# A change to a kernel

A Trainium2 kernel in raw Bass. Each change is traced through the code before it is run; then its result is given, and at the end why.

## The inputs

From the reference program:

~~~python
kernel_name = 'mk_decoder_postln_d1_seqx_r4_51a430'
~~~

The reference program's inputs, by name, type and shape:

~~~text
x: float32 [4, 1024, 256]
ctx_1024: float32 [4, 154, 256]
L0_attn_W_in: float32 [1024, 256]
L0_attn_conv_w: float32 [512, 1, 4]
L0_attn_conv_b: float32 [512]
L0_attn_W_x: float32 [33, 512]
L0_attn_A_log: float32 [512, 16]
L0_attn_D_param: float32 [512]
L0_attn_W_dt: float32 [512, 1]
L0_attn_b_dt: float32 [512]
L0_attn_W_out: float32 [256, 512]
L0_xattn_Wq: float32 [256, 16, 16]
L0_xattn_Wk: float32 [256, 16, 16]
L0_xattn_Wv: float32 [256, 16, 16]
L0_xattn_bq: float32 [16, 16]
L0_xattn_bk: float32 [16, 16]
L0_xattn_bv: float32 [16, 16]
L0_xattn_Wo: float32 [16, 16, 256]
L0_xattn_bo: float32 [256]
L0_ffn_gate_W: float32 [256, 4]
L0_ffn_gate_b: float32 [4]
L0_ffn_W1: float32 [4, 256, 256]
L0_ffn_b1: float32 [4, 256]
L0_ffn_g1: float32 [4, 256]
L0_ffn_be1: float32 [4, 256]
L0_ffn_W2: float32 [4, 256, 256]
L0_ffn_b2: float32 [4, 256]
L0_ffn_g2: float32 [4, 256]
L0_ffn_be2: float32 [4, 256]
~~~

## The kernel

This version passes the check below. Parts that the changes do not touch are left out, as marked.

~~~python
import concourse.bass as bass
from concourse import mybir
from contextlib import ExitStack
import numpy as np
F32 = mybir.dt.float32
BF16 = mybir.dt.bfloat16
ALU = mybir.AluOpType
ACT = mybir.ActivationFunctionType
AX = mybir.AxisListType
P = 128
BATCH, L, DM = 4, 1024, 256
DI, NS, TAPS = 512, 16, 4
CT = DI // P
KT = DM // P
HALF = 512
TT = L // P
TC = 256
HALO = TAPS - 1
CPB = L // TC
NCH = BATCH * CPB
CTT = TC // P
PARTS = 3
BC = 2 * NS
# ... lines 24 to 26 left out
MASKS = 96
PAR_COLS = 98
NL = L // HALF
NH, HD, S = 16, 16, 154
BLK = 32
HG = P // BLK
G = NH // HG
SM = P
SR = S - SM
E = 4
TG = 4
def mamba_block(nc, x, xT, w_in, cw, w_x, w_out, par, ident_sb, ident, sel_bc, sel_p, c_dram, x1, ahead, s_ahead):
    with ExitStack() as ctx:
        def sb(name, shape, dt=F32):
            return ctx.enter_context(nc.sbuf_tensor(name, shape, dt))
        def sem(name):
            return ctx.enter_context(nc.semaphore(name))
# ... lines 44 to 56 left out
        gate = sb("gate", [P, 2, CTT, DI])
# ... lines 58 to 73 left out
        stats = sb("stats", [P, CTT, 6])
        mean = sb("mean", [P, CTT])
        var = sb("var", [P, CTT])
        lnv = sb("lnv", [P, CTT])
        rstd = sb("rstd", [P, CTT])
# ... lines 79 to 83 left out
        def bank(name, n=1):
            return ctx.enter_context(nc.psum_tensor(name, [P, n * HALF], F32))
# ... lines 86 to 108 left out
        s_gate = sem("s_gate")
        s_proj = sem("s_proj")
# ... lines 111 to 124 left out
        s_sum = sem("s_sum")
# ... lines 126 to 128 left out
        s_out = sem("s_out")
        s_r = sem("s_r")
        s_st = sem("s_st")
        s_mv = sem("s_mv")
        s_nw = sem("s_nw")
        s_ln = sem("s_ln")
        s_norm = sem("s_norm")
        def at(i, per, more=0):
# ... lines 137 to 146 left out
        def tokens(i, more=0, count=TC):
# ... lines 148 to 178 left out
            def turn(i, prepare, finish, settle):
                k = shift(i, 1)
                if i[0] is not None or i[1] + 2 < NCH:
                    sp.wait_ge(s_in, at(i, 4, 4))
                    load_xT(shift(i, 2))
                if prepare:
                    load_c(k)
                if settle:
                    store_x1(shift(i, -2))
                    sp.wait_ge(s_x1[i[1] % 2], loads(shift(i, -2)))
                    load_res(i)
# ... lines 190 to 398 left out
            def normalise(k):
                act.wait_ge(s_nw, at(k, 7, 7))
                for t in range(CTT):
                    tile = res[:, k[1] % 2, t, :]
                    nc.scalar.activation(tile, tile, ACT.Identity, scale=rstd[:, t:t + 1],
                                         bias=shift_sb[:, t:t + 1]).then_inc(s_norm, 1)
            def guess(k):
                act.wait_ge(s_nw, at(k, 7, 1))
                nc.scalar.activation(lnv[:, :], var[:, :], ACT.Ln).then_inc(s_ln, 1)
                act.wait_ge(s_ln, at(k, 2, 1))
                nc.scalar.activation(rstd[:, :], lnv[:, :], ACT.Exp, scale=-0.5).then_inc(s_ln, 1)
# ... lines 410 to 500 left out
            def newton(k):
                pool.wait_ge(s_ln, at(k, 2, 2))
                nc.gpsimd.tensor_tensor(newt[:, :], rstd[:, :], rstd[:, :], ALU.mult).then_inc(s_nw, 1)
                pool.wait_ge(s_nw, at(k, 7, 2))
                nc.gpsimd.tensor_tensor(newt[:, :], newt[:, :], var[:, :], ALU.mult).then_inc(s_nw, 1)
                pool.wait_ge(s_nw, at(k, 7, 3))
                nc.gpsimd.tensor_tensor(newt[:, :], newt[:, :], half, ALU.mult).then_inc(s_nw, 1)
                pool.wait_ge(s_nw, at(k, 7, 4))
                nc.gpsimd.tensor_tensor(newt[:, :], one_half, newt[:, :], ALU.subtract).then_inc(s_nw, 1)
                pool.wait_ge(s_nw, at(k, 7, 5))
                nc.gpsimd.tensor_tensor(rstd[:, :], rstd[:, :], newt[:, :], ALU.mult).then_inc(s_nw, 1)
                pool.wait_ge(s_nw, at(k, 7, 6))
                nc.gpsimd.tensor_tensor(shift_sb[:, :], mean[:, :], rstd[:, :], ALU.mult).then_inc(s_nw, 1)
# ... lines 514 to 597 left out
            def turn(i, prepare, finish, settle):
                last, old = shift(i, -1), shift(i, -2)
                work = []
                if finish:
                    work += [(4 * 2 + 1, lambda: take_y(last))]
                if settle:
                    work += [(4 * 0 + 3, lambda: moments(old, 0)), (4 * 1 + 3, lambda: moments(old, 1))]
                def between(place):
                    for p, what in work:
                        if p == place:
                            what()
                for n in range(NS):
                    step(i, n, prepare, between)
# ... lines 611 to 629 left out
def attn_ffn_block(nc, x1, ctxT, ident_sb, w, ahead, s_ahead, g2, be2, bias_rows, before, out):
    U = G * NL
    NT = TT // TG
    with ExitStack() as ctx:
        def sb(name, shape, dt=F32):
            return ctx.enter_context(nc.sbuf_tensor(name, shape, dt))
        def sem(name):
            return ctx.enter_context(nc.semaphore(name))
        wq_sb, wk_sb, wv_sb, wo_sb, w1_sb, w2_sb = (w[n] for n in ("wq", "wk", "wv", "wo", "w1", "w2"))
        bqk_sb, bv_sb, swap_sb, gw_sb, gb_sb = (w[n] for n in ("bqk", "bv", "swap", "gw", "gb"))
# ... lines 640 to 644 left out
        xa = sb("xa", [P, TT, DM])
        xt = sb("xt", [P, TT, DM])
        x1T = sb("x1T_sb", [P, KT, L])
# ... lines 648 to 662 stand in the diff
        lnd = sb("lnd", [P, 2, HALF])
        stats = sb("stats2", [P, TG * E, 6])
        mean = sb("mean2", [P, TG * E])
        var = sb("var2", [P, TG * E])
        lnv = sb("lnv2", [P, TG * E])
        rstd = sb("rstd2", [P, TG * E])
        newt = sb("newt2", [P, TG * E])
        sc = sb("sc", [P, TT, E])
# ... lines 671 to 673 left out
        rank = sb("rank", [P, TT, E])
        wgt = sb("wgt", [P, TT, E])
# ... lines 676 to 682 stand in the diff
        s_prep = sem("a_prep")
        s_split = sem("a_split")
# ... lines 685 to 692 stand in the diff
        s_yt = sem("a_yt")
        s_ytc = sem("a_ytc")
        s_kv = sem("a_kv")
        s_kvc = sem("a_kvc")
        s_q = sem("a_q")
        s_qc = sem("a_qc")
        s_s1 = sem("a_s1")
        s_max = sem("a_max")
        s_mt = sem("a_mt")
        s_qm = sem("a_qm")
        s_s2 = sem("a_s2")
        s_exp = sem("a_exp")
        s_pv = sem("a_pv")
        s_raw = sem("a_raw")
        s_den = sem("a_den")
        s_lnd = sem("a_lnd")
        s_o = sem("a_o")
        s_proj = sem("a_proj")
        s_r = sem("a_r")
        s_st = sem("a_st")
        s_mv = sem("a_mv")
        s_nw = sem("a_nw")
        s_ln = sem("a_ln")
        s_x2 = sem("a_x2")
        s_gate = sem("a_gate")
        s_gd = sem("a_gd")
        s_ge = sem("a_ge")
        s_l1 = sem("a_l1")
        s_l1c = sem("a_l1c")
        s_n1 = sem("a_n1")
# ... lines 723 to 725 left out
        s_l2c = sem("a_l2c")
        s_n2 = sem("a_n2")
        s_shift = sem("a_shift")
        s_tail = sem("a_tail")
        s_scale = sem("a_scale")
        s_gm = sem("a_gm")
        s_acc = sem("a_acc")
# ... lines 733 to 750 stand in the diff
                sp.dma_start(dst, x1[bass.ds(b * L, L), :].rearrange("(t p) n -> p t n", p=P)).then_inc(ready, 16)
# ... lines 752 to 774 stand in the diff
            def transposes(src, bank, done):
                for u in range(NL * KT):
                    half, k = u // KT, u % KT
# ... lines 778 to 781 left out
            def keys_values(b, bank):
# ... lines 783 to 801 left out
            def queries(b):
                pe.wait_ge(s_stage, b * 16 + 16)
                transposes(stage, 4, s_xt)
                for u in range(U):
                    g, half = u // NL, u % NL
                    if u == 0:
                        pe.wait_ge(s_xtc, b * TRB + TRB)
                    elif u >= 4:
                        pe.wait_ge(s_qc, b * U + u - 3)
                    for k in range(KT):
                        last = nc.tensor.matmul(ps[:, 4 + u % 4, :], wq_sb[:, k, g * P:(g + 1) * P],
# ... lines 813 to 852 stand in the diff
                    if u >= 2:
                        pe.wait_ge(s_raw, b * U + u - 1)
                    nc.tensor.matmul(ps[:, 5 + u % 2, :], v_rem[:, g, :], pT_rem[:, u % 2, :],
# ... lines 856 to 888 left out
                for t in range(TG, TT):
                    pe.wait_ge(s_r, b * TT + t - 3)
                    project(t, range(G))
                if more:
# ... lines 893 to 901 stand in the diff
                    for h in range(2):
                        dst = ps[:, 2 * (t % 2) + h, :]
                        nc.tensor.matmul(dst, ones3_sb[:, :], brow[:, h * HALF:(h + 1) * HALF], start=True, stop=False)
# ... lines 905 to 918 stand in the diff
                        m = n * E * KT + c
                        if m >= 3:
                            pe.wait_ge(s_hc, b * NT * E * KT + m - 2)
# ... lines 922 to 927 left out
                    for i in range(TG):
# ... lines 929 to 933 left out
                        for e in range(E):
# ... lines 935 to 944 left out
                                                        skip_group_check=True)
                            if i == 0 and e + 2 < E:
# ... lines 947 to 956 stand in the diff
            queries(0)
            pe.wait_ge(s_qc, U)
            maxima(0)
# ... lines 960 to 963 left out
        def _(act):
            def copy_transposed(b, dst, bank, ready, done):
                for u in range(NL * KT):
                    half, k = u // KT, u % KT
                    act.wait_ge(ready, b * TRB + u + 1)
                    nc.scalar.activation(dst[:, k, half * HALF:(half + 1) * HALF], ps[:, bank + u, :],
                                         ACT.Copy).then_inc(done, 1)
            def query(b, u):
                g, half = u // NL, u % NL
# ... lines 973 to 985 stand in the diff
                    for i in range(2):
                        act.wait_ge(s_s2, b * 3 * U + 3 * u + i + 1)
# ... lines 988 to 991 left out
                def inverse(u):
                    act.wait_ge(s_den, b * U + u + 1)
                    if u >= 2:
                        act.wait_ge(s_o, b * U + u - 1)
# ... lines 996 to 1020 stand in the diff
                    for c in range(E * KT):
                        m = n * E * KT + c
# ... lines 1023 to 1025 left out
                        nc.scalar.activation(hT[:, c, :], ps[:, 4 + m % 3, :], ACT.Relu, scale=lnp_sb[:, c:c + 1],
                                             bias=lnp_sb[:, E * KT + c:E * KT + c + 1]).then_inc(s_hc, 1)
                    for i in range(TG):
                        t = n * TG + i
                        act.wait_ge(s_l2, b * TT + t + 1)
                        nc.scalar.activation(big[:, n, i, :].rearrange("p (a n) -> p a n", a=2),
# ... lines 1032 to 1050 stand in the diff
            copy_transposed(0, x1T, 4, s_xt, s_xtc)
            act.wait_ge(s_prep, 4)
            for u in range(U):
                query(0, u)
            act.wait_ge(s_const, LOADS * 16)
# ... lines 1056 to 1073 stand in the diff
                    nc.gpsimd.tensor_tensor(tile, tile, g2_sb[:, :], ALU.mult).then_inc(s_gm, 1)
                    pool.wait_ge(s_gm, b * TT + t + 1)
                    pool.wait_ge(s_acc, b * ACB + ACB)
                    for e in range(E):
                        nc.gpsimd.tensor_tensor(acc[:, t, :], acc[:, t, :], tile[:, e * DM:(e + 1) * DM],
                                                ALU.add).then_inc(s_sum, 1)
                        pool.wait_ge(s_sum, b * TT * E + E * t + e + 1)
# ... lines 1081 to 1091 stand in the diff
                dve.wait_ge(s_mv, at + 2)
                nc.vector.tensor_tensor(w, w, w, ALU.mult).then_inc(s_mv, 1)
                dve.wait_ge(s_mv, at + 3)
                nc.vector.tensor_scalar(v, v, 1.0 / DM, LN_EPS, ALU.mult, ALU.add).then_inc(s_mv, 1)
                nc.vector.tensor_scalar(m, m, 0.5, None, ALU.mult).then_inc(s_mv, 1)
# ... lines 1097 to 1106 stand in the diff
                dve.wait_ge(s_nw, at + 3)
                nc.vector.tensor_scalar(w, w, -0.5, 1.5, ALU.mult, ALU.add).then_inc(s_nw, 1)
                dve.wait_ge(s_nw, at + 4)
                nc.vector.tensor_tensor(r, r, w, ALU.mult).then_inc(s_nw, 1)
                dve.wait_ge(s_nw, at + 5)
# ... lines 1112 to 1128 stand in the diff
                    rows = slice(BLK * j, BLK * j + SR)
                    nc.vector.tensor_tensor(
# ... lines 1131 to 1206 stand in the diff
                nc.vector.tensor_reduce(smax[:, :], sc[:, :, :], AX.X, ALU.max).then_inc(s_gd, 1)
                nc.vector.tensor_tensor(cmp1[:, :, :, :], other, own, ALU.is_gt).then_inc(s_gd, 1)
# ... lines 1209 to 1218 left out
                nc.vector.tensor_tensor(flat1, flat1, flat2, ALU.add).then_inc(s_gd, 1)
                dve.wait_ge(s_gd, gd + 7)
# ... lines 1221 to 1226 stand in the diff
                                               op0=ALU.is_lt, op1=ALU.mult).then_inc(s_gd, 1)
                dve.wait_ge(s_gd, gd + 9)
                nc.vector.tensor_reduce(wsum[:, :], wgt[:, :, :], AX.X, ALU.add).then_inc(s_gd, 1)
                dve.wait_ge(s_gd, gd + 10)
                nc.vector.reciprocal(wsum[:, :], wsum[:, :]).then_inc(s_gd, 1)
# ... lines 1232 to 1238 stand in the diff
                for e in range(E):
                    for t in range(TT):
                        dve.wait_ge(s_acc, b * ACB + TT * e + t + 1)
# ... lines 1242 to 1264 stand in the diff
                    for e in range(E):
                        tile, c = big[:, NT - 1, i, e * DM:(e + 1) * DM], i * E + e
                        nc.vector.tensor_scalar(tile, tile, mean[:, c:c + 1], scale2[:, c:c + 1],
                                                ALU.subtract, ALU.mult).then_inc(s_tail, 1)
# ... lines 1269 to 1291 stand in the diff
            dve.wait_ge(s_brow, 16)
            row = big[0:3 * BLK, 1, 0:2, :].rearrange("p a n -> p (a n)")
            left = big[0:3 * BLK, 1, 2:4, :].rearrange("p a n -> p (a n)")
# ... lines 1295 to 1301 left out
            nc.vector.tensor_tensor(left[2 * BLK:3 * BLK, :], left[2 * BLK:3 * BLK, :], brow[2 * BLK:3 * BLK, :],
                                    ALU.subtract).then_inc(s_split, 1)
            dve.wait_ge(s_split, 5)
# ... lines 1305 to 1313 stand in the diff
    x1 = nc.dram_tensor("x1_scratch", (BATCH * L, DM), F32).ap()
    channels = lambda a: a.rearrange("(k p) n -> p k n", p=P)
    with ExitStack() as ctx:
        ident_sb = ctx.enter_context(nc.sbuf_tensor("ident_sb", [P, P], F32))
# ... lines 1318 to 1346 left out
    before = np.tri(E, k=-1, dtype=np.float32).reshape(E * E)
# ... lines 1348 to 1354 left out
    def heads(w, spare=0):
# ... lines 1356 to 1399 left out
~~~

## The check

Each version is built for the chip and then run in the instruction-level simulator with its race detector on. The run must end, and the outputs must be finite and agree with the reference within bounds. A version can fail by a data race, a semaphore race, a deadlock, NaN or inf, wrong values, a read of memory that it has not written, or a refusal by the build. The simulator fills memory that was never written with NaN and refuses most reads of bytes that still belong to an earlier tile.

## Change 1, to the kernel above

~~~diff
--- before.py
+++ after.py
@@ -648,15 +648,15 @@
         xT = sb("xT2_sb", [P, KT, L])
         ctx_sb = sb("ctx_sb", [P, KT, S])
         qT = sb("qT", [P, G, L])
-        kTm = sb("kTm", [P, NH, S])
+        kT = sb("kT", [P, G, S])
         kTr = sb("kTr", [P, G, P])
         v_sb = sb("v_sb", [P, NH, BLK])
         v_rem = sb("v_rem", [P, G, P])
         big = sb("big", [P, 2, TG, E * DM])
-        stage = big[:, 0, 0:2, :].rearrange("p a (t n) -> p (a t) n", n=DM)
+        stage = sb("stage", [P, TT, DM])
         pT_rem = sb("pT_rem", [P, 2, HALF])
         oT = sb("oT", [P, G, L])
-        neg = oT[:, :, :].rearrange("p g (t c) -> p (g t) c", c=P)
+        neg = sb("neg", [P, TG * G, P])
         hT = sb("hT", [P, E * KT, HALF])
         pT = hT
         raw = sb("raw", [P, 2, HALF])
@@ -676,7 +676,6 @@
         wsum = sb("wsum", [P, TT])
         acc = sb("acc", [P, TT, DM])
         scale2 = sb("scale2", [P, TG * E])
-        zero = sb("zero", [P, TT * G])
         shift2 = sb("shift2", [P, TG * E])
         ps = ctx.enter_context(nc.psum_tensor("ps", [P, 8, HALF], F32))
         s_const = sem("a_const")
@@ -685,8 +684,6 @@
         s_brow = sem("a_brow")
         s_x = sem("a_x")
         s_stage = sem("a_stage")
-        s_zero = sem("a_zero")
-        s_zero1 = sem("a_zero1")
         s_ctx = sem("a_ctx")
         s_xt = sem("a_xt")
         s_xtc = sem("a_xtc")
@@ -733,18 +730,23 @@
         s_sum = sem("a_sum")
         s_fin = sem("a_fin")
         s_out = sem("a_out")
-        TRB, NWB, LNB = KT * NL, 5 * (2 + 2 * NT), 2 * (2 + 2 * NT)
-        MVB = TT + 2 * TT * E + TT
-        NORMS = 2 + 2 * NT
-        NMB = 6 * NORMS
-        KVB, GDB, ACB = 1 + 3 * HG, 12, TT * (E + 1)
+        TRB = KT * NL
+        NORMS = 1 + 2 * NT
+        STB = TG * E
+        NWB, LNB, NMB, MVB = 5 * NORMS, 2 * NORMS, 6 * NORMS, STB * NORMS
+        KVB, GDB, ACB = 2 + 2 * HG, 12, TT * (E + 1)
+        RB = TT * G // 2
+        HB = RB // 2
         block = ctx.enter_context(nc.Block())
         LOADS = 3
         SHARED = 1
         def turns(eng, turn):
-            with eng.Fori(0, BATCH - 1) as b:
-                turn(b, True)
-            turn(BATCH - 1, False)
+            turn(0, True, False)
+            with eng.Fori(1, BATCH - 1) as b:
+                turn(b, True, True)
+            turn(BATCH - 1, False, True)
+        def rounds():
+            return [("max", r) for r in range(HB)] + [("neg", 0)] + [("max", r) for r in range(HB, RB)] + [("neg", 1)]
         @block.sync
         def _(sp):
             def load_x1(b, dst, ready):
@@ -752,23 +754,27 @@
             def load_ctx(b):
                 sp.dma_start(ctx_sb[:, :, :], ctxT[:, bass.ds(b * S, S)].rearrange("(k p) n -> p k n", p=P)).then_inc(s_ctx, 16)
             load_ctx(0)
-            load_x1(0, stage, s_stage)
+            load_x1(0, stage[:, :, :], s_stage)
             sp.dma_start(big[0:3 * BLK, 1, 0:2, :], bias_rows.rearrange("q (a n) -> q a n", a=2)).then_inc(s_brow, 16)
             load_x1(0, xa[:, :, :], s_x)
             sp.dma_start(g2_sb[:, :], g2.partition_broadcast(P)).then_inc(s_const, 16)
             sp.dma_start(be2_sb[:, :], be2.partition_broadcast(P)).then_inc(s_const, 16)
             sp.dma_start(before_sb[:, :], before.partition_broadcast(P)).then_inc(s_const, 16)
-            def turn(b, more):
+            def store(b):
+                sp.wait_ge(s_fin, b * TT + TT)
+                sp.dma_start(out[bass.ds(b * L, L), :].rearrange("(t p) n -> p t n", p=P), acc[:, :, :]).then_inc(s_out, 16)
+            def turn(b, more, tail):
                 if more:
                     sp.wait_ge(s_xt, b * TRB + TRB)
-                    load_x1(b + 1, stage, s_stage)
+                    load_x1(b + 1, stage[:, :, :], s_stage)
                     sp.wait_ge(s_kv, b * 3 + 3)
                     load_ctx(b + 1)
                     sp.wait_ge(s_r, b * TT + TT)
                     load_x1(b + 1, xa[:, :, :], s_x)
-                sp.wait_ge(s_fin, b * TT + TT)
-                sp.dma_start(out[bass.ds(b * L, L), :].rearrange("(t p) n -> p t n", p=P), acc[:, :, :]).then_inc(s_out, 16)
+                if tail:
+                    store(b - 1)
             turns(sp, turn)
+            store(BATCH - 1)
             sp.wait_ge(s_out, 16 + BATCH * 16)
         @block.tensor
         def _(pe):
@@ -813,40 +819,52 @@
                                                 x1T[:, k, half * HALF:(half + 1) * HALF],
                                                 start=k == 0, stop=k == KT - 1)
                     last.then_inc(s_q, 1)
+            def round_max(b, r, base, free, after=None):
+                if r == 0:
+                    pe.wait_ge(s_kvc, b * KVB + KVB)
+                if r > free:
+                    pe.wait_ge(s_max, b * RB + r - free)
+                if r == HB:
+                    pe.wait_ge(s_qm, b * NL + 1)
+                t, pair = r // 2, 2 * (r % 2)
+                for m in range(2):
+                    for j in range(HG):
+                        rows = slice(BLK * j, BLK * (j + 1))
+                        last = nc.tensor.matmul(ps[:, base + j, m * S:(m + 1) * S], qT[rows, pair + m, t * P:(t + 1) * P],
+                                                kT[rows, pair + m, :], start=True, stop=True)
+                last.then_inc(s_s1, 1)
+            def round_neg(b, half, base):
+                pe.wait_ge(s_max, b * RB + HB * (half + 1))
+                for g in range(G):
+                    for i in range(TG):
+                        last = nc.tensor.transpose(ps[:, base + g, i * P:(i + 1) * P], neg[:, i * G + g, :], ident_sb[:, :])
+                last.then_inc(s_mt, 1)
+            def one_round(b, what, base=4, free=0):
+                kind, r = what
+                if kind == "max":
+                    round_max(b, r, base, free)
+                else:
+                    round_neg(b, r, base)
             def maxima(b):
-                pe.wait_ge(s_kvc, b * KVB + KVB)
-                for u in range(TT * G):
-                    t, g = u // G, u % G
-                    if u >= 4:
-                        pe.wait_ge(s_max, b * TT * G + u - 3)
-                    for i in range(2):
-                        last = nc.tensor.matmul(ps[:, 2 * (u % 4) + i, 0:2 * S], qT[:, g, t * P:(t + 1) * P],
-                                                kTm[:, HG * g + 2 * i:HG * g + 2 * i + 2, :], start=True, stop=True)
-                    last.then_inc(s_s1, 1)
-                pe.wait_ge(s_max, b * TT * G + TT * G)
-                for u in range(U):
-                    g, half = u // NL, u % NL
-                    for i in range(TG):
-                        last = nc.tensor.transpose(ps[:, u, i * P:(i + 1) * P], neg[:, (half * TG + i) * G + g, :],
-                                                   ident_sb[:, :])
-                    last.then_inc(s_mt, 1)
-            def turn(b, more):
+                for what in rounds():
+                    one_round(b, what, base=4 * (what[1] % 2) if what[0] == "max" else 4, free=1)
+            def turn(b, more, tail):
                 def scores(u):
                     g, half = u // NL, u % NL
-                    q = qT[:, g, half * HALF:(half + 1) * HALF]
+                    tokens = slice(half * HALF, (half + 1) * HALF)
+                    if u == 0:
+                        pe.wait_ge(s_qm, b * NL + NL)
+                        if tail:
+                            pe.wait_ge(s_l2c, b * TT)
+                    else:
+                        pe.wait_ge(s_exp, b * 3 * U + 3 * (u - 1) + 2)
                     for j in range(HG):
-                        if u == 0:
-                            pe.wait_ge(s_qm, b * U + j + 1)
-                        elif j % 2 == 0:
-                            pe.wait_ge(s_exp, b * 3 * U + 3 * (u - 1) + j // 2 + 1)
-                        last = nc.tensor.matmul(ps[:, j, :], kTm[:, HG * g + j, 0:SM], q, start=True, stop=True)
-                        if j % 2:
-                            last.then_inc(s_s2, 1)
-                    if u == 0:
-                        pe.wait_ge(s_qm, b * U + U)
-                    else:
+                        rows = slice(BLK * j, BLK * (j + 1))
+                        last = nc.tensor.matmul(ps[:, j, :], kT[rows, g, 0:SM], qT[rows, g, tokens], start=True, stop=True)
+                    last.then_inc(s_s2, 2)
+                    if u:
                         pe.wait_ge(s_exp, b * 3 * U + 3 * u)
-                    nc.tensor.matmul(ps[:, 4, :], kTr[:, g, :], q, start=True, stop=True).then_inc(s_s2, 1)
+                    nc.tensor.matmul(ps[:, 4, :], kTr[:, g, :], qT[:, g, tokens], start=True, stop=True).then_inc(s_s2, 1)
                 def values(u):
                     g = u // NL
                     pe.wait_ge(s_exp, b * 3 * U + 3 * u + 3)
@@ -893,9 +911,20 @@
                     queries(b + 1)
                     pe.wait_ge(s_qc, (b + 1) * U + U)
                     keys_values(b + 1, 4)
+                def gate():
+                    for t in range(TT):
+                        for k in range(KT):
+                            last = nc.tensor.matmul(ps[:, 7, HALF - TT * E + t * E:HALF - TT * E + (t + 1) * E],
+                                                    xT[:, k, t * P:(t + 1) * P], gw_sb[:, k, :],
+                                                    start=k == 0, stop=k == KT - 1)
+                    last.then_inc(s_gate, 1)
                 pe.wait_ge(s_x2, b * TT + TT)
                 transposes(xt, 0, s_yt)
                 pe.wait_ge(s_ytc, b * TRB + TRB)
+                if more:
+                    pe.wait_ge(s_kvc, (b + 1) * KVB + KVB)
+                gate()
+                work = rounds() if more else []
                 for t in range(TT):
                     if t >= 2:
                         pe.wait_ge(s_l1c, b * TT + t - 1)
@@ -905,14 +934,16 @@
                         for k in range(KT):
                             last = nc.tensor.matmul(dst, xT[:, k, t * P:(t + 1) * P], w1_sb[:, k, h * HALF:(h + 1) * HALF],
                                                     start=False, stop=k == KT - 1)
-                    last.then_inc(s_l1, 1)
+                        if h == 1:
+                            last.then_inc(s_l1, 1)
+                        if t == 0 and h == 0:
+                            pe.wait_ge(s_gd, b * GDB + 1)
+                        if work:
+                            one_round(b + 1, work.pop(0))
+                for what in work:
+                    one_round(b + 1, what)
                 if more:
-                    pe.wait_ge(s_kvc, (b + 1) * KVB + KVB)
-                for t in range(TT):
-                    for k in range(KT):
-                        last = nc.tensor.matmul(ps[:, 7, t * E:(t + 1) * E], xT[:, k, t * P:(t + 1) * P], gw_sb[:, k, :],
-                                                start=k == 0, stop=k == KT - 1)
-                last.then_inc(s_gate, 1)
+                    pe.wait_ge(s_qm, (b + 1) * NL + NL)
                 for n in range(NT):
                     pe.wait_ge(s_n1, b * TT + TG * (n + 1))
                     def turn_tiles(c):
@@ -947,10 +978,6 @@
                                 for k in range(KT):
                                     turn_tiles((e + 2) * KT + k)
                         last.then_inc(s_l2, 1)
-                if more:
-                    pe.wait_ge(s_l2c, b * TT + TT)
-                    pe.wait_ge(s_gd, b * GDB + 1)
-                    maxima(b + 1)
             pe.wait_ge(s_ahead, len(ahead) * 16)
             pe.wait_ge(s_prep, 4)
             keys_values(0, 0)
@@ -973,13 +1000,22 @@
                 act.wait_ge(s_q, b * U + u + 1)
                 nc.scalar.activation(qT[:, g, half * HALF:(half + 1) * HALF], ps[:, 4 + u % 4, :], ACT.Identity,
                                      scale=HD ** -0.5, bias=bqk_sb[:, g:g + 1]).then_inc(s_qc, 1)
-            def guess(b, n):
-                cols = TT if n in (0, NORMS - 1) else TG * E
-                act.wait_ge(s_nw, b * NWB + 5 * n + 1)
+            def guess(b, n, count=2 * TT):
+                cols = count if n in (0, NORMS) else STB
+                act.wait_ge(s_nw, b * NWB + (5 * n + 1))
                 nc.scalar.activation(lnv[:, 0:cols], var[:, 0:cols], ACT.Ln).then_inc(s_ln, 1)
-                act.wait_ge(s_ln, b * LNB + 2 * n + 1)
+                act.wait_ge(s_ln, b * LNB + (2 * n + 1))
                 nc.scalar.activation(rstd[:, 0:cols], lnv[:, 0:cols], ACT.Exp, scale=-0.5).then_inc(s_ln, 1)
-            def turn(b, more):
+            def tail_tile(b, i, pairs):
+                if i == 0 and 0 in pairs:
+                    act.wait_ge(s_shift, b + 1)
+                for e in pairs:
+                    c = i * E + e
+                    tile = big[:, NT - 1, i, e * DM:(e + 1) * DM]
+                    last = nc.scalar.activation(tile, tile, ACT.Identity, scale=scale2[:, c:c + 1], bias=shift2[:, c:c + 1])
+                if E - 1 in pairs:
+                    last.then_inc(s_n2, 1)
+            def turn(b, more, tail):
                 def exps(u):
                     if u >= 2:
                         act.wait_ge(s_pv, b * U + u - 1)
@@ -996,25 +1032,33 @@
                     nc.scalar.activation(lnd[:, u % 2, :], ps[:, 7, :], ACT.Ln).then_inc(s_lnd, 1)
                     act.wait_ge(s_lnd, b * 2 * U + 2 * u + 1)
                     nc.scalar.activation(lnd[:, u % 2, :], lnd[:, u % 2, :], ACT.Exp, scale=-1.0).then_inc(s_lnd, 1)
+                cols0 = 2 * TT if tail else TT
                 for u in range(U + 2):
                     if u < U:
                         exps(u)
                     if u >= 2:
                         inverse(u - 2)
+                    if tail and u == 1:
+                        guess(b, -1)
+                    if tail and u >= 2:
+                        tail_tile(b - 1, (u - 2) // 2, (0, 1) if u % 2 == 0 else (2, 3))
                 if more:
                     copy_transposed(b + 1, x1T, 4, s_xt, s_xtc)
                     for u in range(U):
                         query(b + 1, u)
                         if u == 1:
-                            guess(b, 0)
+                            guess(b, 0, cols0)
                 else:
-                    guess(b, 0)
+                    guess(b, 0, cols0)
                 copy_transposed(b, xT, 0, s_yt, s_ytc)
                 for t in range(TT):
                     act.wait_ge(s_l1, b * TT + t + 1)
                     nc.scalar.activation(big[:, t // TG, t % TG, :].rearrange("p (a n) -> p a n", a=2),
                                          ps[:, 2 * (t % 2):2 * (t % 2) + 2, :], ACT.Copy).then_inc(s_l1c, 1)
-                    if t == TG - 1:
+                    if t == 1:
+                        act.wait_ge(s_gd, b * GDB + 5)
+                        nc.scalar.activation(wgt[:, :, :], wgt[:, :, :], ACT.Exp).then_inc(s_ge, 1)
+                    if t == TG:
                         guess(b, 1)
                 guess(b, 2)
                 for n in range(NT):
@@ -1032,19 +1076,11 @@
                                              ps[:, 2 * (t % 2):2 * (t % 2) + 2, :], ACT.Copy).then_inc(s_l2c, 1)
                         if t == TG + 1:
                             guess(b, 3)
-                        if t == 0:
-                            act.wait_ge(s_gd, b * GDB + 5)
-                            nc.scalar.activation(wgt[:, :, :], wgt[:, :, :], ACT.Exp).then_inc(s_ge, 1)
-                guess(b, 4)
-                act.wait_ge(s_shift, b + 1)
-                for i in range(TG if more else SHARED):
-                    for e in range(E):
-                        c = i * E + e
-                        tile = big[:, NT - 1, i, e * DM:(e + 1) * DM]
-                        last = nc.scalar.activation(tile, tile, ACT.Identity, scale=scale2[:, c:c + 1],
-                                                    bias=shift2[:, c:c + 1])
-                    last.then_inc(s_n2, 1)
-                guess(b, 5)
+                if not more:
+                    guess(b, 4)
+                    for i in range(SHARED):
+                        tail_tile(b, i, range(E))
+                    guess(b, 5, TT)
             act.wait_ge(s_ahead, len(ahead) * 16)
             nc.scalar.preload_act_table_set("natural_log_exp_and_others")
             nc.scalar.mul(bqk_sb[:, 0:G], bqk_sb[:, 0:G], HD ** -0.5).then_inc(s_prep, 1)
@@ -1056,18 +1092,11 @@
             turns(act, turn)
         @block.gpsimd
         def _(pool):
-            nc.gpsimd.memset(kTm[:, :, :], 0.0).then_inc(s_prep, 1)
             nc.gpsimd.memset(kTr[:, :, :], 0.0).then_inc(s_prep, 1)
             nc.gpsimd.memset(v_rem[:, :, :], 0.0).then_inc(s_prep, 1)
-            nc.gpsimd.memset(neg, 0.0).then_inc(s_zero, 1)
-            nc.gpsimd.memset(zero[:, :], 0.0).then_inc(s_zero1, 1)
-            zeros = zero[:, :].unsqueeze(2).to_broadcast([P, TT * G, P])
-            pool.wait_ge(s_zero1, 1)
+            nc.gpsimd.memset(neg[:, :, :], 0.0).then_inc(s_prep, 1)
             pool.wait_ge(s_const, LOADS * 16)
-            def turn(b, more):
-                if more:
-                    pool.wait_ge(s_proj, b * TT + TT)
-                    nc.gpsimd.tensor_tensor(neg, zeros, zeros, ALU.add).then_inc(s_zero, 1)
+            def turn(b, more, tail):
                 for t in range(TT if more else TT - TG + SHARED):
                     tile = big[:, t // TG, t % TG, :]
                     pool.wait_ge(s_n2, b * TT + t + 1)
@@ -1081,11 +1110,10 @@
             turns(pool, turn)
         @block.vector
         def _(dve):
-            COUNTS = [TT] + [TG * E] * (2 * NT) + [TT]
-            def aggregate(b, n):
-                count, at = COUNTS[n], b * NMB + 6 * n
+            def aggregate(b, n, count=STB):
+                at = b * NMB + 6 * n
                 m, v, w, st = mean[:, 0:count], var[:, 0:count], newt[:, 0:count], stats[:, 0:count, :]
-                dve.wait_ge(s_st, b * MVB + sum(COUNTS[:n + 1]))
+                dve.wait_ge(s_st, b * MVB + (STB * n + (STB if n < NORMS else TT)))
                 nc.vector.tensor_tensor(m, st[:, :, 1], st[:, :, 4], ALU.add).then_inc(s_mv, 1)
                 nc.vector.tensor_tensor(w, st[:, :, 1], st[:, :, 4], ALU.subtract).then_inc(s_mv, 1)
                 nc.vector.tensor_tensor(v, st[:, :, 2], st[:, :, 5], ALU.add).then_inc(s_mv, 1)
@@ -1097,10 +1125,10 @@
                 dve.wait_ge(s_mv, at + 5)
                 nc.vector.scalar_tensor_tensor(out=v, in0=w, scalar=0.25, in1=v, op0=ALU.mult,
                                                op1=ALU.add).then_inc(s_nw, 1)
-            def newton(b, n):
-                cols, at = COUNTS[n], b * NWB + 5 * n
+            def newton(b, n, cols=STB):
+                at = b * NWB + 5 * n
                 v, r, w = var[:, 0:cols], rstd[:, 0:cols], newt[:, 0:cols]
-                dve.wait_ge(s_ln, b * LNB + 2 * n + 2)
+                dve.wait_ge(s_ln, b * LNB + (2 * n + 2))
                 nc.vector.tensor_tensor(w, r, r, ALU.mult).then_inc(s_nw, 1)
                 dve.wait_ge(s_nw, at + 2)
                 nc.vector.tensor_tensor(w, w, v, ALU.mult).then_inc(s_nw, 1)
@@ -1112,17 +1140,12 @@
             def keys_values(b, bank):
                 dve.wait_ge(s_kv, b * 3 + 3)
                 keys = ps[:, bank:bank + 2, :].rearrange("p a (g n) -> p (a g) n", n=256)
+                nc.vector.tensor_tensor(kT[:, :, :], keys[:, :, 0:S], bqk_sb[:, G:2 * G].unsqueeze(2).to_broadcast([P, G, S]),
+                                        ALU.add).then_inc(s_kvc, 1)
+                dve.wait_ge(s_kvc, b * KVB + 1)
                 for j in range(HG):
                     rows = slice(BLK * j, BLK * (j + 1))
-                    heads = kTm[rows, :, :].rearrange("p (g j) n -> p g j n", j=HG)[:, :, j, :]
-                    nc.vector.tensor_tensor(heads, keys[rows, :, 0:S],
-                                            bqk_sb[rows, G:2 * G].unsqueeze(2).to_broadcast([BLK, G, S]),
-                                            ALU.add).then_inc(s_kvc, 1)
-                for j in range(HG):
-                    rows = slice(BLK * j, BLK * (j + 1))
-                    heads = kTm[rows, :, :].rearrange("p (g j) n -> p g j n", j=HG)[:, :, j, :]
-                    dve.wait_ge(s_kvc, b * KVB + 1 + j)
-                    nc.vector.tensor_copy(kTr[rows, :, BLK * j:BLK * j + SR], heads[:, :, SM:S]).then_inc(s_kvc, 1)
+                    nc.vector.tensor_copy(kTr[rows, :, BLK * j:BLK * j + SR], kT[rows, :, SM:S]).then_inc(s_kvc, 1)
                 nc.vector.tensor_tensor(v_sb[:, :, :].rearrange("p h c -> p (h c)"), ps[:, bank + 2, :], bv_sb[:, :],
                                         ALU.add).then_inc(s_kvc, 1)
                 for j in range(HG):
@@ -1131,76 +1154,59 @@
                         v_rem[rows, :, BLK * j:BLK * (j + 1)], ps[rows, bank + 3, 0:P].rearrange("p (g c) -> p g c", c=BLK),
                         bv_sb[rows, :].rearrange("p (g j c) -> p g j c", j=HG, c=BLK)[:, :, j, :],
                         ALU.add).then_inc(s_kvc, 1)
-            def maxima(b, units=range(TT * G)):
-                dve.wait_ge(s_zero, b + 1)
-                for u in units:
-                    t, g = u // G, u % G
-                    dve.wait_ge(s_s1, b * TT * G + u + 1)
-                    nc.vector.tensor_reduce(neg[:, u, :].rearrange("p (j c) -> p j c", c=BLK)[:, :, HD],
-                                            ps[:, 2 * (u % 4):2 * (u % 4) + 2, 0:2 * S].rearrange("p a (h n) -> p a h n", n=S),
-                                            AX.X, ALU.max).then_inc(s_max, 1)
-            def subtract_maxima(b):
-                for u in range(U):
-                    g, half = u // NL, u % NL
-                    q = qT[:, g, half * HALF:(half + 1) * HALF]
-                    dve.wait_ge(s_mt, b * U + u + 1)
-                    nc.vector.tensor_tensor(q, q, ps[:, u, :], ALU.subtract).then_inc(s_qm, 1)
-            def measure(b, n, ready):
-                for i in range(TG):
-                    dve.wait_ge(ready, b * TT + TG * n + i + 1)
-                    for e in range(E):
-                        nc.vector.bn_stats(stats[:, i * E + e, :], big[:, n, i, e * DM:(e + 1) * DM]).then_inc(s_st, 1)
+            def round_max(b, r, base):
+                u = (r % HB) * 2
+                dve.wait_ge(s_s1, b * RB + r + 1)
+                nc.vector.tensor_reduce(neg[:, u:u + 2, :].rearrange("p m (j c) -> p j m c", c=BLK)[:, :, :, HD],
+                                        ps[:, base:base + HG, 0:2 * S].rearrange("p j (m n) -> p j m n", n=S),
+                                        AX.X, ALU.max).then_inc(s_max, 1)
+            def round_neg(b, half, base):
+                q = qT[:, :, half * HALF:(half + 1) * HALF]
+                dve.wait_ge(s_mt, b * NL + half + 1)
+                nc.vector.tensor_tensor(q, q, ps[:, base:base + G, :], ALU.subtract).then_inc(s_qm, 1)
+            def one_round(b, what, base=4):
+                kind, r = what
+                if kind == "max":
+                    round_max(b, r, base)
+                else:
+                    round_neg(b, r, base)
+            def maxima(b):
+                for what in rounds():
+                    one_round(b, what, base=4 * (what[1] % 2) if what[0] == "max" else 4)
+            def measure(b, n, i, ready):
+                dve.wait_ge(ready, b * TT + (TG * n + i + 1))
+                for e in range(E):
+                    nc.vector.bn_stats(stats[:, i * E + e, :], big[:, n, i, e * DM:(e + 1) * DM]).then_inc(s_st, 1)
             def weigh(b, n):
                 nc.vector.tensor_tensor(scale2[:, :], rstd[:, :],
                                         wgt[:, TG * n:TG * (n + 1), :].rearrange("p t e -> p (t e)"),
                                         ALU.mult).then_inc(s_scale, 1)
-                dve.wait_ge(s_scale, b * NT + n + 1)
-            def normalise(n, scales, done):
-                for i in range(TG):
-                    for e in range(E):
-                        c = i * E + e
-                        tile = big[:, n, i, e * DM:(e + 1) * DM]
-                        last = nc.vector.tensor_scalar(tile, tile, mean[:, c:c + 1], scales[:, c:c + 1],
-                                                       ALU.subtract, ALU.mult)
-                    last.then_inc(done, 1)
-            def turn(b, more):
-                def take(u):
-                    dve.wait_ge(s_pv, b * U + u + 1)
-                    if u >= 2:
-                        dve.wait_ge(s_o, b * U + u - 1)
-                    nc.vector.tensor_copy(raw[:, u % 2, :], ps[:, 5 + u % 2, :]).then_inc(s_raw, 1)
-                def divide(u):
-                    g, half = u // NL, u % NL
-                    dve.wait_ge(s_lnd, b * 2 * U + 2 * u + 2)
-                    nc.vector.tensor_tensor(oT[:, g, half * HALF:(half + 1) * HALF], raw[:, u % 2, :], lnd[:, u % 2, :],
-                                            ALU.mult).then_inc(s_o, 1)
-                for u in range(U + 2):
-                    if u >= 2:
-                        divide(u - 2)
-                    if u < U:
-                        take(u)
-                dve.wait_ge(s_x, b * 16 + 16)
+                dve.wait_ge(s_scale, b * NT + (n + 1))
+            def normalise(n, i, scales, done):
+                for e in range(E):
+                    c = i * E + e
+                    tile = big[:, n, i, e * DM:(e + 1) * DM]
+                    last = nc.vector.tensor_scalar(tile, tile, mean[:, c:c + 1], scales[:, c:c + 1],
+                                                   ALU.subtract, ALU.mult)
+                last.then_inc(done, 1)
+            def weigh_last(b):
+                newton(b, 2 * NT)
+                weigh(b, NT - 1)
+                nc.vector.scalar_tensor_tensor(out=shift2[:, :], in0=mean[:, :], scalar=-1.0, in1=scale2[:, :],
+                                               op0=ALU.mult, op1=ALU.mult).then_inc(s_shift, 1)
+            def final_stats(b, t, c):
+                dve.wait_ge(s_sum, b * TT * E + E * (t + 1))
+                nc.vector.bn_stats(stats[:, c, :], acc[:, t, :]).then_inc(s_st, 1)
+            def final(b, c):
                 for t in range(TT):
-                    dve.wait_ge(s_proj, b * TT + t + 1)
-                    nc.vector.tensor_tensor(xt[:, t, :], xa[:, t, :], ps[:, t % 4, 0:DM], ALU.add).then_inc(s_r, 1)
-                    dve.wait_ge(s_r, b * TT + t + 1)
-                    nc.vector.bn_stats(stats[:, t, :], xt[:, t, :]).then_inc(s_st, 1)
-                aggregate(b, 0)
-                newton(b, 0)
-                for t in range(TT):
-                    nc.vector.tensor_scalar(xt[:, t, :], xt[:, t, :], mean[:, t:t + 1], rstd[:, t:t + 1],
-                                            ALU.subtract, ALU.mult).then_inc(s_x2, 1)
-                if more:
-                    keys_values(b + 1, 4)
-                for n in range(NT):
-                    measure(b, n, s_l1c)
-                    aggregate(b, 1 + n)
-                    newton(b, 1 + n)
-                    normalise(n, rstd, s_n1)
+                    nc.vector.tensor_scalar(acc[:, t, :], acc[:, t, :], mean[:, c + t:c + t + 1],
+                                            rstd[:, c + t:c + t + 1], ALU.subtract, ALU.mult).then_inc(s_fin, 1)
+            def gate_scores(b):
+                dve.wait_ge(s_gate, b + 1)
+                nc.vector.tensor_tensor(sc[:, :, :], ps[:, 7, HALF - TT * E:HALF].rearrange("p (t e) -> p t e", e=E),
+                                        gb_sb[:, :].unsqueeze(1).to_broadcast([P, TT, E]), ALU.add).then_inc(s_gd, 1)
+            def gate_ranks(b):
                 gd = b * GDB
-                dve.wait_ge(s_gate, b + 1)
-                nc.vector.tensor_tensor(sc[:, :, :], ps[:, 7, 0:TT * E].rearrange("p (t e) -> p t e", e=E),
-                                        gb_sb[:, :].unsqueeze(1).to_broadcast([P, TT, E]), ALU.add).then_inc(s_gd, 1)
                 dve.wait_ge(s_gd, gd + 1)
                 own = sc[:, :, :].unsqueeze(3).to_broadcast([P, TT, E, E])
                 other = sc[:, :, :].unsqueeze(2).to_broadcast([P, TT, E, E])
@@ -1221,6 +1227,8 @@
                 nc.vector.tensor_reduce(rank[:, :, :].rearrange("p t e -> p (t e)"),
                                         cmp1[:, :, :, :].rearrange("p t e f -> p (t e) f"), AX.X,
                                         ALU.add).then_inc(s_gd, 1)
+            def gate_weights(b):
+                gd = b * GDB
                 dve.wait_ge(s_ge, b + 1)
                 dve.wait_ge(s_gd, gd + 8)
                 nc.vector.scalar_tensor_tensor(out=wgt[:, :, :], in0=rank[:, :, :], scalar=1.5, in1=wgt[:, :, :],
@@ -1232,7 +1240,73 @@
                 dve.wait_ge(s_gd, gd + 11)
                 nc.vector.tensor_tensor(wgt[:, :, :], wgt[:, :, :], wsum[:, :].unsqueeze(2).to_broadcast([P, TT, E]),
                                         ALU.mult).then_inc(s_gd, 1)
-                dve.wait_ge(s_gd, gd + 12)
+            def turn(b, more, tail):
+                def take(u):
+                    dve.wait_ge(s_pv, b * U + u + 1)
+                    if u >= 2:
+                        dve.wait_ge(s_o, b * U + u - 1)
+                    nc.vector.tensor_copy(raw[:, u % 2, :], ps[:, 5 + u % 2, :]).then_inc(s_raw, 1)
+                def divide(u):
+                    g, half = u // NL, u % NL
+                    dve.wait_ge(s_lnd, b * 2 * U + 2 * u + 2)
+                    nc.vector.tensor_tensor(oT[:, g, half * HALF:(half + 1) * HALF], raw[:, u % 2, :], lnd[:, u % 2, :],
+                                            ALU.mult).then_inc(s_o, 1)
+                for u in range(U + 2):
+                    if tail and u == 0:
+                        for i in range(TG):
+                            measure(b - 1, NT - 1, i, s_l2c)
+                        aggregate(b, -1)
+                    if tail and u == 2:
+                        weigh_last(b - 1)
+                    if u >= 2:
+                        divide(u - 2)
+                    if u < U:
+                        take(u)
+                cols = 2 * TT if tail else TT
+                dve.wait_ge(s_x, b * 16 + 16)
+                for t in range(TT):
+                    dve.wait_ge(s_proj, b * TT + t + 1)
+                    nc.vector.tensor_tensor(xt[:, t, :], xa[:, t, :], ps[:, t % 4, 0:DM], ALU.add).then_inc(s_r, 1)
+                    dve.wait_ge(s_r, b * TT + t + 1)
+                    nc.vector.bn_stats(stats[:, t, :], xt[:, t, :]).then_inc(s_st, 1)
+                    if tail:
+                        final_stats(b - 1, t, TT + t)
+                aggregate(b, 0, cols)
+                newton(b, 0, cols)
+                for t in range(TT):
+                    nc.vector.tensor_scalar(xt[:, t, :], xt[:, t, :], mean[:, t:t + 1], rstd[:, t:t + 1],
+                                            ALU.subtract, ALU.mult).then_inc(s_x2, 1)
+                if more:
+                    keys_values(b + 1, 4)
+                if tail:
+                    final(b - 1, TT)
+                gate_scores(b)
+                work = rounds() if more else []
+                def advance():
+                    if work:
+                        one_round(b + 1, work.pop(0))
+                for t in range(TT):
+                    advance()
+                    if t == TG:
+                        aggregate(b, 1)
+                        newton(b, 1)
+                    if t:
+                        measure(b, (t - 1) // TG, (t - 1) % TG, s_l1c) if t != TG else None
+                    if t == 1:
+                        gate_ranks(b)
+                    advance()
+                    if t == 2:
+                        gate_weights(b)
+                    if t >= TG:
+                        normalise(0, t - TG, rstd, s_n1)
+                while work:
+                    advance()
+                measure(b, 1, TG - 1, s_l1c)
+                aggregate(b, 2)
+                newton(b, 2)
+                for i in range(TG):
+                    normalise(1, i, rstd, s_n1)
+                dve.wait_ge(s_gd, b * GDB + GDB)
                 dve.wait_ge(s_out, b * 16 + 16)
                 for t in range(TT):
                     nc.vector.tensor_scalar(acc[:, t, :], xt[:, t, :], 2.0, None, ALU.mult).then_inc(s_acc, 1)
@@ -1242,23 +1316,19 @@
                         nc.vector.scalar_tensor_tensor(out=acc[:, t, :], in0=be2_sb[:, e * DM:(e + 1) * DM],
                                                        scalar=wgt[:, t, e:e + 1], in1=acc[:, t, :], op0=ALU.mult,
                                                        op1=ALU.add).then_inc(s_acc, 1)
-                for n in range(NT):
-                    measure(b, n, s_l2c)
-                    if more and n == NT - 1:
-                        maxima(b + 1, range(0, 4))
-                    aggregate(b, 1 + NT + n)
-                    if more and n == NT - 1:
-                        maxima(b + 1, range(4, 8))
-                    newton(b, 1 + NT + n)
-                    weigh(b, n)
-                    if n < NT - 1:
-                        normalise(n, scale2, s_n2)
-                nc.vector.scalar_tensor_tensor(out=shift2[:, :], in0=mean[:, :], scalar=-1.0, in1=scale2[:, :],
-                                               op0=ALU.mult, op1=ALU.mult).then_inc(s_shift, 1)
-                if more:
-                    maxima(b + 1, range(8, TT * G))
-                    subtract_maxima(b + 1)
-                pooled = TT if more else TT - TG + SHARED
+                for i in range(TG):
+                    measure(b, 0, i, s_l2c)
+                aggregate(b, 1 + NT)
+                newton(b, 1 + NT)
+                weigh(b, 0)
+                for i in range(TG):
+                    normalise(0, i, scale2, s_n2)
+            def last_tail(b):
+                for i in range(TG):
+                    measure(b, NT - 1, i, s_l2c)
+                aggregate(b, 2 * NT)
+                weigh_last(b)
+                pooled = TT - TG + SHARED
                 left = TT - pooled
                 for t in range(pooled, TT):
                     i = t % TG
@@ -1269,23 +1339,21 @@
                     dve.wait_ge(s_tail, (t - pooled) * (E + 1) + E)
                     tile = big[:, NT - 1, i, :]
                     nc.vector.tensor_tensor(tile, tile, g2_sb[:, :], ALU.mult).then_inc(s_tail, 1)
-                for e in range(E if left else 0):
+                for e in range(E):
                     dve.wait_ge(s_tail, left * (E + 1 + e))
                     for t in range(pooled, TT):
                         nc.vector.tensor_tensor(acc[:, t, :], acc[:, t, :], big[:, NT - 1, t % TG, e * DM:(e + 1) * DM],
                                                 ALU.add).then_inc(s_tail, 1)
-                if left:
-                    dve.wait_ge(s_tail, left * (2 * E + 1))
-                for t in list(range(pooled, TT)) + list(range(pooled)):
-                    if t < pooled:
-                        dve.wait_ge(s_sum, b * TT * E + E * (t + 1))
+                dve.wait_ge(s_tail, left * (2 * E + 1))
+                for t in range(pooled, TT):
                     nc.vector.bn_stats(stats[:, t, :], acc[:, t, :]).then_inc(s_st, 1)
-                aggregate(b, NORMS - 1)
-                newton(b, NORMS - 1)
-                for t in range(TT):
-                    nc.vector.tensor_scalar(acc[:, t, :], acc[:, t, :], mean[:, t:t + 1], rstd[:, t:t + 1],
-                                            ALU.subtract, ALU.mult).then_inc(s_fin, 1)
+                for t in range(pooled):
+                    final_stats(b, t, t)
+                aggregate(b, NORMS, TT)
+                newton(b, NORMS, TT)
+                final(b, 0)
             dve.sem_inc(s_out, 16)
+            dve.sem_inc(s_st, TT)
             dve.wait_ge(s_ahead, len(ahead) * 16)
             dve.wait_ge(s_prep, 4)
             keys_values(0, 0)
@@ -1305,9 +1373,9 @@
             nc.vector.tensor_copy(brow[2 * BLK:3 * BLK, :], left[2 * BLK:3 * BLK, :]).then_inc(s_split, 1)
             dve.wait_ge(s_split, 6)
             maxima(0)
-            subtract_maxima(0)
             dve.wait_ge(s_const, LOADS * 16)
             turns(dve, turn)
+            last_tail(BATCH - 1)
 def decoder_block(nc, x, xT, w_in, cw, w_x, w_out, par, ident, sel_bc, sel_p, ctxT, wq, wk, wv, wo, bqk, bv, swap,
                   w1, w2, gw, gb, lnp, bias_rows, ones3, g2, be2, before, out):
     c_dram = nc.dram_tensor("c_scratch", (NCH * NS, TC), F32).ap()
~~~

### Trace

1. The hunks, in order.
 - Buffers: `kTm` becomes `kT` [P,4,154]. `stage` and `neg` leave `big` and `oT` for their own space. `zero`, `s_zero` and `s_zero1` go.
 - Constants: NORMS is 5, STB 16, MVB 80, NWB 25, LNB 10, NMB 30, KVB 10, RB 16, HB 8. `turns` peels turn 0 and adds `tail`.
 - Sync: `store(b - 1)` runs one turn late.
 - Tensor: `round_max` and `round_neg` on four banks, row-tiled `scores`, `gate` in bank 7 columns 480..511, rounds of b+1 interleaved with the first FFN layer.
 - Scalar: `guess(b, -1)`, `tail_tile`, the gate's Exp moved to t == 1, the first-layer guess moved to t == TG.
 - GpSimd: memsets of `kTr`, `v_rem` and `neg`.
 - Vector: new `keys_values`, rounds, per-tile `measure` and `normalise`, deferred tail, `last_tail`, and `dve.sem_inc(s_st, TT)`.

2. Space. Per partition `kTm` frees 16·154·4 = 9856 bytes and `zero` 128. `kT` adds 2464, `stage` 8192, `neg` 8192. Net growth is 8864 bytes. The total cannot be formed, since many allocations are left out.

3. Does `s_prep` still reach 4? Three GpSimd memsets plus `nc.scalar.mul(...).then_inc(s_prep, 1)` give 4. The `neg` memset is therefore ordered before `maxima(0)` on VectorE by `dve.wait_ge(s_prep, 4)`. Only column HD of each block is written later, so the other zeros persist, and the removed re-zeroing was needed only while `neg` lay in `oT`.

4. `keys_values` increments `s_kvc` 1 + 4 + 1 + 4 = 10 times, equal to KVB = 2 + 2·4. The copies into `kTr` follow `dve.wait_ge(s_kvc, b * KVB + 1)`, so `kT` is written before it is read.

5. Could row tiles collide in a PSUM bank? In `round_max`, j selects rows 32j and bank `base + j`, so each row tile keeps its own bank, as the Trainium skill's PSUM page requires of different row tiles. With alternating bases and `free=1`, round r waits for `s_max` of r − 1, which means round r − 2 is read. `round_neg` 0 waits for 8, and round 8 waits for `s_qm` of 1. With `free=0` each round waits for all earlier reductions. The gate result in bank 7 is read before round 0, because `pe.wait_ge(s_gd, b * GDB + 1)` stands ahead of it.

6. Round indices: r = 0 gives t 0, groups 0 and 1, `neg` slots 0 and 1; r = 7 gives t 3, slots 14 and 15; r = 15 gives t 7, the same slots in the second half. The transpose reads `i * G + g`, which matches. The reduce takes [P,4,2,154] into [P,4,2], so shapes agree.

7. `last.then_inc(s_s2, 2)`: the skill's overview says compute semaphores increment by 1. Whether the builder enforces that on a matmul is not shown. The total of 3 per u still matches `s_s2` waits of 3u + i + 1. The question stays open as a small risk.

8. Deferred tail counters. `aggregate(b, -1)` uses `at` = 30b − 6 and `s_st` of 80b. `guess(b, -1)` waits for `s_nw` of 25b − 4, and `newton(b - 1, 4)` for `s_ln` of 10b. These are consistent provided each turn contributes n = 0..3. ScalarE reaches `guess(b, -1)` after `exps(1)`, while VectorE issues the aggregate before `take(0)`, so no cycle forms there.

9. `acc` and the store: `s_out` starts at 16, and `dve.wait_ge(s_out, b * 16 + 16)` in turn b needs b stores, which are the stores of 0..b−1. Sync issues `store(b - 1)` in turn b after `final(b - 1, TT)`. This closes.

10. `s_st` in turn 0, by hand. `dve.sem_inc(s_st, TT)` gives 8. The eight `bn_stats` on `xt` raise it to 16. `aggregate(0, 0, cols)` waits for 0·80 + 16·0 + 16 = 16, which is met.

11. The first-layer loop on VectorE in turn 0. The line is `measure(b, (t - 1) // TG, (t - 1) % TG, s_l1c) if t != TG else None`, under `if t:`.
 - t = 0: two `advance()` calls, no measure.
 - t = 1: measures n 0, i 0; `s_st` 20.
 - t = 2: i 1; `s_st` 24.
 - t = 3: i 2; `s_st` 28.
 - t = 4 = TG: `advance()`, then `aggregate(b, 1)`.

12. `aggregate(0, 1)` waits for `b * MVB + (STB * n + STB)` = 16 + 16 = 32. The value is 28. Does another line measure tile (0, 3)? At t = 4 the `measure` follows the aggregate, and is skipped anyway by `if t != TG else None`. At t = 5 the index is (4 // 4, 0) = (1, 0). After the loop only `measure(b, 1, TG - 1, s_l1c)` runs for the first layer. Tile i = 3 of n = 0 is never measured there; the whole first layer measures seven tiles, 28 increments where 32 are needed.

13. Could another engine supply the missing 4? Every printed increment of `s_st` in this block is on VectorE: `measure`, `final_stats`, the `xt` loop, `last_tail` and the start-up `sem_inc`. All later ones sit behind the blocked wait on the same in-order queue. The left-out vector lines lie inside the gate chain, whose printed steps count `s_gd`, and the brow split, whose printed steps count `s_split`. The exact meeting of 16 in step 10 leaves no surplus.

14. What follows the stop: ScalarE at t == TG enters `guess(b, 1)` and waits for `s_nw` of 6, which `aggregate(0, 1)` would have given. TensorE soon waits on `s_max` or `s_l1c`. Sync finishes its turn 0 loads, then in turn 1 waits for values that never come. No engine can advance.

15. Is anything met earlier? Up to this point in turn 0 the printed waits order `qT`, `kT`, `neg`, `big` and the banks. For `wgt`, `act.wait_ge(s_gd, b * GDB + 5)` and `dve.wait_ge(s_ge, b + 1)` order the Exp against the vector reads. The gate steps at t = 1 and t = 2 make progress: l1c of tile 1 precedes the Exp wait, and `gate_ranks` needs only l1c of tile 0.

16. Weighing: the shortfall of 4 on `s_st` is certain on every schedule in turn 0. The increment by 2 and the unformed space total are only possible refusals. The forecast is a hang: VectorE waits for its own increments, which no remaining instruction ahead of the wait can make.

Verdict before the run: it deadlocks (chance of passing: 3 in 100).

### Result

The version deadlocked.

~~~text
DeadlockException: Deadlock detected!
simulate(): machine quiescent with 66 timeline(s) still parked — deadlock:
  core 0 I-10918: parked on SemWait { wait: SyncWait { sync_type: semaphore, id: 180, ant_name: Some("a_nw"), wait_mode: sem_ge_imm, wait_value: Some(6), wait_reg: None }, receive_overhead_ns: 8 }
  core 0 I-11658: parked on SemWait { wait: SyncWait { sync_type: semaphore, id: 193, ant_name: Some("a_n2"), wait_mode: sem_ge_imm, wait_value: Some(1), wait_reg: None }, receive_overhead_ns: 35 }
[cut]
~~~

## Trying a fix

Steps 11 to 14 hold. In the cut message, `a_nw` 6 is ScalarE's `guess(0, 1)` and `a_n2` 1 is GpSimd's tile wait. Tile (0, 3) needs its measure ahead of `aggregate(b, 1)`; moving the `measure` line there and dropping its exclusion supplies four increments and data.

~~~diff
--- before.py
+++ after.py
@@ -1288,9 +1288,9 @@
                 for t in range(TT):
                     advance()
+                    if t:
+                        measure(b, (t - 1) // TG, (t - 1) % TG, s_l1c)
                     if t == TG:
                         aggregate(b, 1)
                         newton(b, 1)
-                    if t:
-                        measure(b, (t - 1) // TG, (t - 1) % TG, s_l1c) if t != TG else None
                     if t == 1:
                         gate_ranks(b)
~~~

At t = 4 `s_st` reaches 32 before `aggregate(0, 1)`, then 48 and 64 at the next two aggregates. `s_l1c` of 4 precedes ScalarE's wait in `guess(0, 1)`, and TensorE signals tile 4 before its round 9, so no new cycle forms. Tile (1, 0) overwrites `stats` only after the aggregate. The deferred tail and the Fori turns have not run yet and may hide a race, but their printed counts close. Chance of passing: 83 in 100.

The patched version passed the check.

The run confirms that measuring tile (0, 3) ahead of `aggregate(b, 1)` ends the hang, and the check found no second fault in the deferred tail or the later turns; the patched version was not run on a chip. The patch cures the fault: the missing statistics are now computed, so the wait and its data both close. The only wait it adds is the one on `s_l1c` inside the measure of tile (0, 3), and it gives up no part of the change. `newton(b, 1)` could also stand after the second `advance()`, since its reader `normalise` comes later still.

## Why change 1 failed

The rule is semaphore arithmetic in the code: a `wait_ge` opens only if the increments already made and those that can still come reach its value, and an engine whose wait needs its own increments from behind that wait in an in-order queue never makes them.

Before the change, `measure(b, n, s_l1c)` looped over all TG tiles and stood directly ahead of `aggregate(b, 1 + n)`, so the count was always complete.

A chip would be harmed too: the Trainium skill's page "Debugging Trainium Hangs" lists an unsatisfiable semaphore wait as a usual cause of a kernel hang. Not run there.

The trace in hindsight. Steps 11 and 12 decided it, and step 13 closed the way out through another engine.

Step 7's doubt about `last.then_inc(s_s2, 2)` and step 2's unformed space total are settled for the build and simulator: the kernel was built, and the patched version keeps both. What a chip does with the increment of 2 is not run. Step 13 rested partly on left-out vector lines, which it judged by the counts printed around them; the result agrees.

To carry over. When a per-tile statistics loop is software-pipelined around an aggregate, list which tiles are measured before the aggregate's wait and compare their increments with its threshold. A trip that skips a measure needs another line that measures that tile first.
